# A change to a kernel

A Trainium2 kernel in Tile for eight cores. Each change is traced through the code before it is run; then its result is given, and at the end why.

## The inputs

From the reference program:

~~~python
kernel_name = 'mk_xattn_seq_d2_seqx_r8_20038a'
~~~

The reference program's inputs, by name, type and shape, before any split over the cores:

~~~text
x: bfloat16 [64, 64, 256]
ctx_2048: bfloat16 [64, 64, 256]
L0_xattn_Wg: bfloat16 [32, 64]
L0_xattn_bg: bfloat16 [32]
L0_xattn_Wtheta: bfloat16 [32, 64]
L0_xattn_btheta: bfloat16 [32]
L0_xattn_Wphi: bfloat16 [32, 64]
L0_xattn_bphi: bfloat16 [32]
L0_xattn_Wz: bfloat16 [64, 32]
L0_xattn_bz: bfloat16 [64]
L0_xattn_gamma: bfloat16 [64]
L0_xattn_beta: bfloat16 [64]
L1_xattn_ln1_w: bfloat16 [256]
L1_xattn_ln1_b: bfloat16 [256]
L1_xattn_ln2_w: bfloat16 [256]
L1_xattn_ln2_b: bfloat16 [256]
L1_xattn_maa_x: bfloat16 [256]
L1_xattn_maa_w1: bfloat16 [256, 160]
L1_xattn_maa_w2: bfloat16 [5, 32, 256]
L1_xattn_maa_stack: bfloat16 [5, 256]
L1_xattn_time_decay: bfloat16 [256]
L1_xattn_decay_w1: bfloat16 [256, 64]
L1_xattn_decay_w2: bfloat16 [64, 256]
L1_xattn_faaaa: bfloat16 [32, 8]
L1_xattn_Wr: bfloat16 [256, 256]
L1_xattn_Wk: bfloat16 [256, 256]
L1_xattn_Wv: bfloat16 [256, 256]
L1_xattn_Wg: bfloat16 [256, 256]
L1_xattn_Wo: bfloat16 [256, 256]
L1_xattn_gn_w: bfloat16 [256]
L1_xattn_gn_b: bfloat16 [256]
L1_xattn_ffn_maa_k: bfloat16 [256]
L1_xattn_ffn_maa_r: bfloat16 [256]
L1_xattn_ffn_Wk: bfloat16 [256, 256]
L1_xattn_ffn_Wr: bfloat16 [256, 256]
L1_xattn_ffn_Wv: bfloat16 [256, 256]
~~~

## The kernel

This version passes the check below.

~~~python
import ml_dtypes
import numpy as np
import concourse.bass as bass
from concourse import mybir
from concourse.kernels.custom_comms.operand import get_peer_info
from concourse.libnrt import PhysicalAddress, logical_to_physical_core_id
ALU = mybir.AluOpType
AF = mybir.ActivationFunctionType
AX = mybir.AxisListType
BF = mybir.dt.bfloat16
F32 = mybir.dt.float32
B, C, CI, E = 8, 64, 32, 256
EPS = 1e-5
GROUPS = [list(range(8))]
def input_shard_spec():
    ranks = ("core_a", "core_b", "hbm")
    return {"x": (ranks, None, None), "ctx_2048": (ranks, None, None)}
def _constants():
    p = np.arange(128)
    ident = np.eye(128)
    blk = (p[:, None] // 8 == p[None, :] // 8).astype(np.float64)
    cols = {}
    parts = []
    at = 0
    def put(name, a):
        nonlocal at
        cols[name] = (at, at + a.shape[1])
        parts.append(a)
        at += a.shape[1]
    put("ident", ident)
    put("ones", np.ones((128, 128)))
    put("mean", np.full((128, 128), 1 / 256))
    put("ctr", ident - 1 / 256)
    put("nmean", np.full((128, 128), -1 / 256))
    put("blk", blk)
    put("blkm", blk / 8)
    put("c8", ident - blk / 8)
    for d in range(8):
        put(f"ce{d}", blk * ((p[None, :] % 8 == d) - 1 / 8))
    return np.concatenate(parts, 1).astype(ml_dtypes.bfloat16), cols
def kernel(tc, ins, outs):
    nc = tc.nc
    V, S, G, T = nc.vector, nc.scalar, nc.gpsimd, nc.tensor
    mm = T.matmul
    table, cols = _constants()
    ctab = nc.inline_tensor(table, name="ctab")
    L0 = lambda n: ins["L0_xattn_" + n]
    L1 = lambda n: ins["L1_xattn_" + n]
    with tc.sbuf_pool(name="w", bufs=1) as wp:
        qbc = lambda ap: ap.rearrange("p q (b c) -> p q b c", b=B)
        def ps(shape, dtype=F32):
            return pp.tile(shape, dtype, name="mm")
        def sb(name, shape, dtype=BF):
            return wp.tile(shape, dtype, name=name)
        w0 = tc.sbuf_pool(name="w0", bufs=1)
        t0 = tc.sbuf_pool(name="t0", bufs=2)
        w0p, tp = w0.__enter__(), t0.__enter__()
        def sb0(name, shape, dtype=BF):
            return w0p.tile(shape, dtype, name=name)
        xa = sb0("xa", [128, 4, E])
        ca = sb0("ca", [128, 4, E])
        wph = sb0("wph", [32, 2, 64])
        wth = sb0("wth", [32, 2, 64])
        wg0 = sb0("wg0", [32, 2, 64])
        bph = sb0("bph", [32, 1])
        wz = sb0("wz", [64, 32])
        con = sb("con", [128, table.shape[1]])
        K = lambda n: con[:, cols[n][0] : cols[n][1]]
        dup = lambda ap: ap.unsqueeze(1).to_broadcast([32, 2, 64])
        nc.sync.dma_start(out=wph[:], in_=dup(L0("Wphi")[:, :]))
        nc.scalar.dma_start(out=wth[:], in_=dup(L0("Wtheta")[:, :]))
        nc.sync.dma_start(out=ca[:], in_=ins["ctx_2048"].rearrange("b c e -> (b c) e").rearrange("(g p) e -> p g e", p=128))
        nc.scalar.dma_start(out=con[:, 0:256], in_=ctab[:, 0:256])
        nc.sync.dma_start(out=xa[:], in_=ins["x"].rearrange("b c e -> (b c) e").rearrange("(g p) e -> p g e", p=128))
        nc.scalar.dma_start(out=bph[:], in_=L0("bphi").rearrange("(a b) -> a b", b=1))
        nc.sync.dma_start(out=wz[:], in_=L0("Wz")[:, :])
        nc.scalar.dma_start(out=wg0[:], in_=dup(L0("Wg")[:, :]))
        wraw = {}
        for i, n in enumerate(("Wv", "Wk", "Wr", "Wg", "Wo", "ffn_Wk", "ffn_Wr", "ffn_Wv")):
            wraw[n] = sb("r_" + n, [128, 2, E])
            nc.sync.dma_start(out=wraw[n][:], in_=L1(n).rearrange("(k p) e -> p k e", p=128))
        amat = sb0("amat", [128, 2, 64])
        gmat = sb0("gmat", [128, 2, 64])
        gz = sb0("gz", [128, 4, 2, 2, 66])
        V.memset(amat[:], 0.0)
        V.memset(gmat[:], 0.0)
        G.memset(gz[:, :, :, :, 64:65], 1.0)
        S.preload_act_table_set("exp_and_others")
        vr = sb("vr", [32, E])
        names = ["ln1_w", "ln1_b", "ln2_w", "ln2_b", "maa_x", "time_decay", "gn_w", "gn_b", "ffn_maa_k", "ffn_maa_r"]
        row = {n: i for i, n in enumerate(names)}
        for n, i in row.items():
            G.dma_start(out=vr[i : i + 1, :], in_=L1(n).rearrange("(a e) -> a e", a=1))
        row["u"] = 10
        G.dma_start(out=vr[10:11, :], in_=L1("faaaa").rearrange("h s -> (h s)").rearrange("(a e) -> a e", a=1))
        row["stack"] = 11
        G.dma_start(out=vr[11:16, :], in_=L1("maa_stack")[:, :])
        for j in range(2):
            G.dma_start(out=vr[16 + 8 * j : 24 + 8 * j, :], in_=ins["ctx_2048"][:, j, :])
        gb = sb("gb", [128, 2, 64])
        G.dma_start(out=gb[:, 0], in_=L0("gamma").rearrange("(a e) -> a e", a=1).to_broadcast([128, 64]))
        G.dma_start(out=gb[:, 1], in_=L0("beta").rearrange("(a e) -> a e", a=1).to_broadcast([128, 64]))
        s0 = sb("s0", [128, 2, B, 8])
        for h in range(2):
            G.dma_start(
                out=s0[:, h],
                in_=ins["ctx_2048"]
                .rearrange("b c e -> b (c e)")[:, 512 + 1024 * h : 1536 + 1024 * h]
                .rearrange("b (p d) -> p b d", d=8),
            )
        w1 = sb("w1", [128, 2, 384])
        V.memset(w1[:].bitcast(F32), 0.0)
        w2 = sb("w2", [128, 3, E])
        V.memset(w2[:].bitcast(F32), 0.0)
        oneb = sb("oneb", [128, 1], F32)
        V.memset(oneb[:], 0.0)
        for half in range(2):
            V.memset(oneb[64 * half + 32 : 64 * half + 33], 30.0)
        for h in range(2):
            nc.sync.dma_start(
                out=w1[:, h, 0:320].rearrange("p (i k) -> p i k", k=64)[:, :, 0:32],
                in_=L1("maa_w1")[128 * h : 128 * h + 128, :].rearrange("p (i k) -> p i k", k=32),
            )
        for half in range(2):
            n = 3 - half
            nc.sync.dma_start(
                out=w2[64 * half : 64 * half + 32, 0:n, :],
                in_=L1("maa_w2")[half::2].rearrange("i k e -> k i e"),
            )
            nc.sync.dma_start(
                out=w2[64 * half + 32 : 64 * half + 33, 0:n, :], in_=L1("maa_stack")[half::2].unsqueeze(0),
            )
        dw1 = sb("dw1", [128, 2, 64])
        nc.sync.dma_start(out=dw1[:], in_=L1("decay_w1").rearrange("(h p) o -> p h o", h=2))
        dw2 = sb("dw2", [65, E])
        nc.sync.dma_start(out=dw2[64:65, :], in_=L1("time_decay").rearrange("(a e) -> a e", a=1))
        nc.sync.dma_start(out=dw2[0:64, :], in_=L1("decay_w2")[:, :])
        nc.sync.dma_start(out=con[:, 256:], in_=ctab[:, 256:])
        pp0 = tc.psum_pool(name="ps0", bufs=3)
        pq0 = pp0.__enter__()
        p0 = lambda tag, shape, bufs, dtype=F32: pq0.tile(shape, dtype, name=tag, bufs=bufs)
        idle = sb0("idle", [128, 512])
        V.memset(idle[:], 0.0)
        pwarm = p0("t", [128, 512], 2)
        for i in range(10):
            mm(pwarm[:], lhsT=idle[:, 0:128], rhs=idle[:], start=True, stop=True)
        pa = p0("f", [128, 66], 4)
        mm(pa[:, 0:64], lhsT=wph[:].rearrange("k a b -> k (a b)"), rhs=wth[:, 0], start=True, stop=True)
        mm(pa[:, 64:65], lhsT=wth[:].rearrange("k a b -> k (a b)"), rhs=bph[:], start=True, stop=True)
        for j in range(2):
            V.tensor_copy(amat[64 * j : 64 * j + 64, j], pa[64 * j : 64 * j + 64, 0:64])
        qb = sb("qb", [128, 1], F32)
        V.tensor_copy(qb[:], pa[:, 64:65])
        pz = p0("f", [32, 64], 4, BF)
        T.transpose(pz[:], wz[:], K("ident")[0:64, 0:64])
        wzt = sb0("wzt", [32, 64])
        V.tensor_copy(wzt[:], pz[:])
        pm = p0("f", [128, 64], 4)
        mm(pm[:], lhsT=wg0[:].rearrange("k a b -> k (a b)"), rhs=wzt[:].rearrange("k (c q) -> k q c", q=4), start=True, stop=True)
        for j in range(2):
            V.tensor_copy(gmat[64 * j : 64 * j + 64, j], pm[64 * j : 64 * j + 64, :])
        qts = [sb0(f"qt{i}", [128, 2, E]) for i in range(2)]
        for i in range(2):
            pq = p0("f", [128, 2, E], 4)
            mm(pq[:], lhsT=amat[:].rearrange("k a b -> k (a b)"), rhs=ca[:, 2 * i : 2 * i + 2, :], start=True, stop=True)
            S.activation(qts[i][:], pq[:], AF.Identity, bias=qb[:])
        def mix(n, w, i):
            width = w.shape[2]
            cur, prv = sb(f"mc_{n}", [128, 2, width]), sb(f"mp_{n}", [128, 2, width])
            for h in range(2):
                G.tensor_scalar(cur[:, h, 0:width], w[:, h], der[:, i, h : h + 1], None, ALU.mult)
                G.tensor_scalar(prv[:, h, 0:width], w[:, h], col(n, h), None, ALU.mult)
            mixed[n] = (cur, prv)
        wys = sb("wys", [128, 2, 2, 4, 2, 4, 16])
        pstat = p0("stat", [1, 256], 1)
        pairs = B // 2
        pfs, ets = {}, {}
        def scores(g):
            pf = [p0("f", [128, 2, E], 4) for _ in range(2)]
            for h in range(2):
                for bb in range(2):
                    hp = slice(64 * bb, 64 * bb + 64)
                    mm(pf[bb][:, h], lhsT=qts[g // 2][hp, g % 2, h * 128 : h * 128 + 128], rhs=xa[hp, g, :], start=True, stop=True)
                    pfs[g, bb] = pf[bb]
        def top(g, bb):
            nm = tp.tile([128, 2], F32, name="nm", bufs=4)
            V.tensor_reduce(nm[:], pfs[g, bb][:], AX.X, ALU.max, negate=True)
            return nm
        def expo(g, bb, nm):
            et = tp.tile([128, 2, E], BF, name="et", bufs=4)
            for h in range(2):
                S.activation(et[:, h], pfs[g, bb][:, h], AF.Exp, bias=nm[:, h : h + 1])
            ets[g, bb] = et
        def values(g):
            pg = p0("t", [128, 2, 2, 128], 2)
            for gg in range(2):
                for jh in range(2):
                    mm(pg[:, gg, jh], lhsT=xa[:, g + gg, jh * 128 : jh * 128 + 128],
                       rhs=gmat[:].rearrange("k a b -> k (a b)"), start=True, stop=True)
            S.copy(gz[:, g : g + 2].rearrange("p g j b l -> p (g j) b l")[:, :, :, 0:64],
                   pg[:].rearrange("p g j (b l) -> p (g j) b l", b=2))
        def turned(g, bb):
            pt = p0("t", [128, 2, E], 2, BF)
            for jh in range(2):
                for ih in range(2):
                    T.transpose(pt[:, jh, ih * 128 : ih * 128 + 128], ets[g, bb][:, ih, jh * 128 : jh * 128 + 128], K("ident"))
            return pt
        def stats(g):
            pair = wys[:, g // 2].rearrange("p s q h b c -> p s q h (b c)")[:, :, :, :, 32 * (g % 2) : 32 * (g % 2) + 32]
            for h in range(2):
                mm(pstat[:], lhsT=K("ones")[:, 0:1], rhs=pair[:, :, :, h].rearrange("p s q n -> p (s q) n"),
                   start=g + h == 0, stop=g + h == 4)
        scores(0)
        nms = [top(0, bb) for bb in range(2)]
        values(0)
        for bb in range(2):
            expo(0, bb, nms[bb])
        scores(1)
        mixed = {}
        for g in range(pairs):
            nxt = g + 1 < pairs
            if g == 1:
                values(2)
            etts = []
            for bb in range(2):
                pt = turned(g, bb)
                if nxt:
                    nm = top(g + 1, bb)
                ett = tp.tile([128, 2, E], BF, name="ett", bufs=3)
                V.tensor_copy(ett[:], pt[:])
                etts.append(ett)
                if nxt:
                    expo(g + 1, bb, nm)
            pw = p0("w", [128, 2, 2, 65], 1)
            for bb in range(2):
                for ih in range(2):
                    for jh in range(2):
                        mm(pw[:, bb, ih, :], lhsT=etts[bb][:, jh, ih * 128 : ih * 128 + 128], rhs=gz[:, g, jh, bb, 0:65],
                           start=jh == 0, stop=jh == 1)
            if g + 2 < pairs:
                scores(g + 2)
            rc = tp.tile([128, 2, 2, 1], F32, name="rc")
            V.reciprocal(rc[:], pw[:, :, :, 64:65])
            for bb in range(2):
                V.tensor_tensor(
                    wys[:, g // 2, 0, :, :, 2 * (g % 2) + bb, :],
                    pw[:, bb, :, 0:64].rearrange("p h (q c) -> p q h c", q=4),
                    rc[:, bb].unsqueeze(1).to_broadcast([128, 4, 2, 16]), ALU.mult,
                )
            pair = wys[:, g // 2].rearrange("p s q h b c -> p s q h (b c)")[:, :, :, :, 32 * (g % 2) : 32 * (g % 2) + 32]
            S.activation(pair[:, 1], pair[:, 0], AF.Square)
            if g:
                stats(g - 1)
            if g == 1:
                vec = sb("vec", [128, 2, 32], F32)
                vst = sb("vst", [128, 2, 2, B])
                for h in range(2):
                    pv = p0("t", [128, 32], 2, BF)
                    T.transpose(pv[:], vr[:, h * 128 : h * 128 + 128], K("ident")[0:32, 0:32])
                    S.copy(vec[:, h], pv[:])
                    S.copy(vst[:, h].rearrange("p j b -> p (j b)"), pv[:, 16:32])
                col = lambda n, h, i=0: vec[:, h, row[n] + i : row[n] + i + 1]
                der = sb("der", [128, 5, 2], F32)
                for i, n in enumerate(("maa_x", "ffn_maa_k", "ffn_maa_r")):
                    G.tensor_scalar(der[:, i], vec[:, :, row[n]], -1.0, 1.0, ALU.mult, ALU.add)
                for i, n in enumerate(("gn_w", "gn_b")):
                    G.tensor_scalar(der[:, 3 + i], vec[:, :, row[n]], 0.5, None, ALU.mult)
                mix("maa_x", w1, 0)
                lnb = sb("lnb", [128, 2, 2])
                for i, n in enumerate(("ln2_b", "ln1_b")):
                    G.tensor_copy(lnb[:, i], vec[:, :, row[n]])
                    for h in range(2):
                        G.tensor_scalar(vst[:, h, i], vst[:, h, i], col(n, h), None, ALU.subtract)
                lnb2 = lnb[:, 0]
                b1x = sb("b1x", [128, 4, 2, 64])
                G.tensor_copy(b1x[:], lnb[:, 1].unsqueeze(1).unsqueeze(3).to_broadcast([128, 4, 2, 64]))
                blku = sb("blku", [128, 2, 128])
                for h in range(2):
                    G.tensor_scalar(blku[:, h], K("blk"), col("u", h), None, ALU.mult)
        stats(pairs - 1)
        epst = sb("epst", [128, 1], F32)
        G.memset(epst[:], EPS)
        onef = sb("onef", [8, 128], F32)
        G.memset(onef[:], 1.0 / (64 * 256))
        stat = sb("stat", [1, 8, 16], F32)
        V.tensor_reduce(stat[:], pstat[:].rearrange("p (m b c) -> p m c b", b=2, c=16), AX.X, ALU.add)
        every = sb("every", [8, 128], F32)
        spare = sb("spare", [1, 4], F32)
        S.activation(spare[:, 0:1], stat[:, 0, 0:1], AF.Abs_reciprocal_sqrt, bias=epst[0:1])
        with tc.collective(replica_groups=GROUPS, shared_outs=[every[:]], sems=1) as cc:
            (recv,) = cc.sems
            inc = cc.remote_dma_broadcast_einops(every[:], stat[:].rearrange("p m c -> p (m c)"), remote_sem=recv, repeat="R p f -> S (R p) f")
            cc.wait_inc(recv, inc, acquire=[every[:]])
        pp0.__exit__(None, None, None)
        psl = tc.psum_pool(name="ps", bufs=6)
        pp = psl.__enter__()
        wt = {}
        def turn(n, eng, scale=None):
            wt[n] = sb("t_" + n, [128, 2, E])
            pw = ps([128, 2, E], BF)
            for h in range(2):
                for k in range(2):
                    T.transpose(pw[:, h, k * 128 : k * 128 + 128], wraw[n][:, k, h * 128 : h * 128 + 128], K("ident"))
            if scale is not None:
                S.activation(wt[n][:], pw[:], AF.Copy, scale=scale)
            else:
                (V.tensor_copy if eng is V else S.copy)(wt[n][:], pw[:])
        xt = sb("xt", [128, 2, 4, 2, 64])
        for g in range(2):
            px = ps([128, 2, 256], BF)
            for h in range(2):
                for i in range(2):
                    T.transpose(px[:, h, i * 128 : i * 128 + 128], xa[:, 2 * g + i, h * 128 : h * 128 + 128], K("ident"))
            S.copy(xt[:, g], px[:].rearrange("p h (n q) -> p q h n", q=4))
        pcs = [pp.tile([128, 2, 256], F32, name="patt", bufs=2) for _ in range(2)]
        def centre(g, src, first):
            for h in range(2):
                mm(pcs[g][:, h], lhsT=K("ctr"), rhs=src[:, :, h], start=first and h == 0, stop=False)
                mm(pcs[g][:, h], lhsT=K("nmean"), rhs=src[:, :, 1 - h], start=False, stop=not first and h == 1)
        perm = lambda ap: ap.rearrange("p (c q) -> p q c", q=4)
        gexp = sb("gexp", [128, 4, 8, 16])
        G.tensor_copy(gexp[:], perm(gb[:, 0]).unsqueeze(2).to_broadcast([128, 4, 8, 16]))
        wyg = sb("wyg", [128, 2, 512])
        for n in ("Wv", "Wk"):
            turn(n, V)
        for g in range(2):
            V.tensor_tensor(wyg[:, g], wys[:, g, 0].rearrange("p q h b c -> p (q h b c)"),
                            gexp[:].rearrange("p q a c -> p (q a c)"), ALU.mult)
        for n in ("Wr", "Wg"):
            turn(n, V)
        pst = ps([128, 2, 64])
        mm(pst[:].rearrange("p s l -> p (s l)"), lhsT=onef[:], rhs=every[:], start=True, stop=True)
        pb = ps([128, 3])
        for o in range(3):
            for h in range(2):
                mm(pb[:, o : o + 1], lhsT=w1[:, h, 128 * o : 128 * o + 128], rhs=lnb[:, 1, h : h + 1], start=h == 0, stop=h == 1)
        for g in range(2):
            centre(g, xt[:, g], True)
        thb = sb("thb", [128, 3], F32)
        V.tensor_tensor(thb[:], pb[:], oneb[:].to_broadcast([128, 3]), ALU.add)
        mean, msq, var = (sb(f"bn{i}", [128, 64], F32) for i in range(3))
        v4 = lambda ap: ap.rearrange("p (q c) -> p q c", q=4)
        S.activation(msq[:], pst[:, 0], AF.Square)
        V.tensor_tensor(var[:], pst[:, 1], msq[:], ALU.subtract)
        rse = sb("rse", [128, 4, 8, 16])
        S.activation(rse[:], v4(var[:]).unsqueeze(2).to_broadcast([128, 4, 8, 16]), AF.Abs_reciprocal_sqrt, bias=epst[:])
        sh = sb("sh", [128, 3, 4, 16])
        S.copy(sh[:, 0], v4(pst[:, 0]))
        G.tensor_tensor(sh[:, 1], sh[:, 0], perm(gb[:, 0]), ALU.mult)
        G.tensor_tensor(sh[:, 2], sh[:, 1], rse[:, :, 0], ALU.mult)
        G.tensor_tensor(sh[:, 1], perm(gb[:, 1]), sh[:, 2], ALU.subtract)
        t0.__exit__(None, None, None)
        w0.__exit__(None, None, None)
        tpl = tc.sbuf_pool(name="t", bufs=1)
        tp = tpl.__enter__()
        vdram = nc.dram_tensor("vdram", [2, 128, 512], BF)
        fl = lambda ap: ap.rearrange("p q h n -> p (q h n)")
        tds, w4s = [], []
        for g in range(2):
            w4 = sb(f"w4{g}", [128, 4, 8, 16], F32)
            G.memset(w4[:, :, :, 0:1], 0.0)
            w4s.append(w4)
            td = sb(f"td{g}", [65, 4, 64])
            G.memset(td[64:65], 1.0)
            tds.append(td)
        fins = [sb(f"fin{g}", [128, 2, E]) for g in range(2)]
        def late_weights():
            turn("ffn_Wk", S)
            turn("ffn_Wr", S)
            for i, n in ((1, "k"), (2, "r")):
                cur, prv = sb(f"mc_{n}", [128, 2, E]), sb(f"mp_{n}", [128, 2, E])
                w, name = wt["ffn_W" + n], "ffn_maa_" + n
                for h in range(2):
                    S.activation(cur[:, h], w[:, h], AF.Copy, scale=der[:, i, h : h + 1])
                    S.activation(prv[:, h], w[:, h], AF.Copy, scale=col(name, h))
                mixed[name] = (cur, prv)
            turn("Wo", S)
            turn("ffn_Wv", S, 0.5)
            pw = ps([128, 2, E])
            for h in range(2):
                for o in range(2):
                    for k in range(2):
                        mm(pw[:, h, o * 128 : o * 128 + 128], lhsT=wraw["Wo"][:, k, h * 128 : h * 128 + 128],
                           rhs=K("ctr" if k == o else "nmean"), start=k == 0, stop=k == 1)
            S.copy(woc[:], pw[:])
            pb = ps([128, 2])
            for h in range(2):
                for k in range(2):
                    mm(pb[:, h : h + 1], lhsT=wt["ffn_Wk"][:, k, h * 128 : h * 128 + 128], rhs=lnb2[:, k : k + 1], start=k == 0, stop=k == 1)
            S.copy(kb[:], pb[:])
        kb = sb("kb", [128, 2], F32)
        woc = sb("woc", [128, 2, E])
        LOOP = ("ad", "sd", "rsd")
        def one(g):
            def t(name, shape, dtype=BF):
                return tp.tile(shape, dtype, name=f"{name}_{g}", bufs=2 if name in LOOP else 1)
            def rstd(parts, w, n):
                pvar = ps([128, n])
                for i, sq in enumerate(parts):
                    mm(pvar[:], lhsT=w, rhs=sq, start=i == 0, stop=i == len(parts) - 1)
                rs = t("rs", [128, n])
                S.activation(rs[:], pvar[:], AF.Abs_reciprocal_sqrt, bias=epst[:])
                return rs
            zs = t("zs", [128, 4, 2, 64])
            V.tensor_tensor(fl(zs[:]), wyg[:, g], rse[:].rearrange("p q a c -> p (q a c)"), ALU.mult)
            pc = pcs[g]
            centre(g, zs, False)
            yield
            sq = t("sq", [128, 2, 256])
            S.activation(sq[:], pc[:], AF.Square)
            us = t("un", [128, 2, 256])
            for h in range(2):
                V.tensor_scalar(us[:, h], pc[:, h], col("ln1_w", h), None, ALU.mult)
            rs = rstd([sq[:, 0], sq[:, 1]], K("mean"), 256)
            zc = t("zc", [128, 2, 256])
            S.copy(zc[:], pc[:])
            xp = t("xp", [128, 5, 2, 64])
            V.tensor_tensor(
                xp[:, 1:5].rearrange("p q h n -> p h q n"), us[:].rearrange("p h (q n) -> p h q n", q=4),
                rs[:].rearrange("p (q n) -> p q n", q=4).unsqueeze(1).to_broadcast([128, 2, 4, 64]), ALU.mult,
            )
            blocks = xp[:].rearrange("p q h (b c) -> p q (h b) c", b=4)
            V.tensor_copy(
                xp[:, 0].rearrange("p h (b c) -> p h b c", b=4)[:, :, :, 0:1],
                vst[:, :, 1, 4 * g : 4 * g + 4].unsqueeze(3),
            )
            V.tensor_copy(blocks[:, 0, :, 1:16], blocks[:, 4, :, 0:15])
            cur, prv = xp[:, 1:5], xp[:, 0:4]
            sx = t("sx", [128, 4, 2, 64])
            V.tensor_tensor(fl(sx[:]), fl(prv), fl(cur), ALU.subtract)
            xn = t("xn", [128, 4, 2, 64])
            G.tensor_tensor(fl(xn[:]), fl(cur), fl(b1x[:]), ALU.add)
            z = t("z", [128, 2, 4, 64])
            G.tensor_tensor(
                zs[:].rearrange("p q h (b c) -> p q (h b) c", b=4), zs[:].rearrange("p q h (b c) -> p q (h b) c", b=4),
                sh[:, 1].unsqueeze(2).to_broadcast([128, 4, 8, 16]), ALU.add,
            )
            G.tensor_tensor(z[:].rearrange("p h q n -> p q h n"), zs[:], xt[:, g], ALU.add)
            zf = lambda h: z[:, h].rearrange("p q n -> p (q n)")
            if g == 1:
                S.activation(spare[:, 2:3], rs[0:1, 0:1], AF.Exp)
            yield
            wc, wpv = mixed["maa_x"]
            th = t("th", [128, 3, 256])
            for a, b in ((1, 3), (0, 1)):
                pth = ps([128, b - a, 256])
                for o in range(a, b):
                    oo = slice(128 * o, 128 * o + 128)
                    for h in range(2):
                        mm(pth[:, o - a], lhsT=wc[:, h, oo], rhs=cur[:, :, h], start=h == 0, stop=False)
                    for h in range(2):
                        mm(pth[:, o - a], lhsT=wpv[:, h, oo], rhs=prv[:, :, h], start=False, stop=h == 1)
                for o in range(a, b):
                    S.activation(th[:, o], pth[:, o - a], AF.Tanh, bias=thb[:, o : o + 1])
            def mixed_inputs(which):
                pys = []
                for i, *_ in which:
                    py = ps([128, 4, 2, 64])
                    strip = slice(64 * (i % 2), 64 * (i % 2) + 64)
                    for h in range(2):
                        mm(py[:, :, h], lhsT=w2[strip, i // 2, h * 128 : h * 128 + 128], rhs=th[strip, i // 2], start=True, stop=True)
                    pys.append(py)
                out = []
                for (i, via, eng), py in zip(which, pys):
                    y = t(f"y{i}", [128, 4, 2, 64])
                    if via is S:
                        S.copy(y[:], py[:])
                        V.tensor_tensor(fl(y[:]), fl(y[:]), fl(sx[:]), ALU.mult)
                    else:
                        V.tensor_tensor(fl(y[:]), fl(py[:]), fl(sx[:]), ALU.mult)
                    if eng is None:
                        out.append(y)
                        continue
                    x5 = t(f"x5{i}", [128, 4, 2, 64])
                    eng.tensor_tensor(fl(x5[:]), fl(y[:]), fl(xn[:]), ALU.add)
                    out.append(x5)
                return out
            def project(x5, n):
                po = ps([128, 4, 2, 64])
                for h in range(2):
                    for k in range(2):
                        mm(po[:, :, h], lhsT=wt[n][:, k, h * 128 : h * 128 + 128], rhs=x5[:, :, k], start=k == 0, stop=k == 1)
                return po
            yield
            x5v, yw = mixed_inputs(((2, V, V), (1, S, None)))
            yield
            vt = t("vt", [128, 4, 2, 64])
            S.copy(vt[:], project(x5v, "Wv")[:])
            nc.scalar.dma_start(out=vdram[g], in_=fl(vt[:]))
            vrep = t("vrep", [128, 8, 512])
            src = vdram[g].rearrange("(h d) t -> h d t", d=8)
            for i in range(2):
                nc.sync.dma_start(
                    out=vrep[:, 4 * i : 4 * i + 4],
                    in_=src[:, 4 * i : 4 * i + 4].unsqueeze(1).to_broadcast([16, 8, 4, 512]),
                )
            pd = ps([64, 4, 64])
            for i, q in enumerate((3, 0, 2, 1)):
                for x in (xn, yw):
                    for k in range(2):
                        mm(pd[:, i], lhsT=dw1[:, k, :], rhs=x[:, q, k], start=x is xn and k == 0, stop=x is yw and k == 1)
            td = tds[g]
            S.activation(td[0:64].rearrange("p q n -> p (q n)"), pd[:].rearrange("p q n -> p (q n)"), AF.Tanh)
            x5k, x5r = mixed_inputs(((0, S, V), (3, S, G)))
            yield
            pe = ps([128, 4, 2, 64])
            for h in range(2):
                mm(pe[:, :, h], lhsT=dw2[:, h * 128 : h * 128 + 128], rhs=td[:], start=True, stop=True)
            ex = t("ex", [128, 10, 128])
            S.activation(
                ex[:, 2:10].rearrange("p (a b) n -> p a b n", a=2)[:, :, 0:2],
                pe[:].rearrange("p (a b) h n -> p a b (h n)", a=2), AF.Exp,
            )
            kt_ = t("kt", [128, 4, 2, 64])
            S.copy(kt_[:], project(x5k, "Wk")[:])
            V.tensor_tensor(ex[:, 1:5:3], ex[:, 2:4], ex[:, 6:8], ALU.add)
            V.tensor_tensor(ex[:, 8], ex[:, 6], ex[:, 7], ALU.add)
            V.tensor_tensor(ex[:, 0:6:5], ex[:, 2:4], ex[:, 8].unsqueeze(1).to_broadcast([128, 2, 128]), ALU.add)
            e4 = t("e4", [128, 8, 16])
            V.tensor_tensor(e4[:].rearrange("p a c -> p (a c)"), ex[:, 1], ex[:, 4], ALU.add)
            dc = t("dc", [128, 9, 128])
            S.activation(dc[:, 0:3], ex[:, 0:3], AF.Exp, scale=-1.0)
            w4 = w4s[g]
            S.activation(w4[:, :, :, 1:16], e4[:, :, 0:15].unsqueeze(1).to_broadcast([128, 4, 8, 15]), AF.Exp, scale=-1.0)
            S.activation(dc[:, 3:9], ex[:, 3:9], AF.Exp, scale=-1.0)
            q128 = lambda x: x[:].rearrange("p q h n -> p q (h n)")
            kv, vv = q128(kt_), q128(vt)
            kd = t("kd", [128, 4, 128])
            G.tensor_copy(kd[:, 3], kv[:, 3])
            V.tensor_tensor(kd[:, 0:3], kv[:, 0:3], dc[:, 0:3], ALU.mult)
            kdf = kd[:].rearrange("p q n -> p (q n)")
            def outer(i):
                ad = t("ad", [128, 4, 4, 128])
                for j in range(2):
                    V.tensor_tensor(
                        ad[:, 2 * j : 2 * j + 2].rearrange("p d q n -> p d (q n)"), vrep[:, 4 * i + 2 * j : 4 * i + 2 * j + 2],
                        kdf.unsqueeze(1).to_broadcast([128, 2, 512]), ALU.mult,
                    )
                pu = ps([128, 4, 8, 16])
                for q in range(4):
                    mm(pu[:, :, :, 1:16], lhsT=K("ident"),
                       rhs=ad[:, :, q].rearrange("p d (a c) -> p d a c", c=16)[:, :, :, 0:15], start=q == 0, stop=q == 3)
                mm(pu[:, :, :, 0].rearrange("p d (h b) -> p d h b", h=2), lhsT=K("ident"),
                   rhs=s0[:, :, 4 * g : 4 * g + 4, 4 * i : 4 * i + 4].rearrange("p h b d -> p d h b"), start=True, stop=True)
                return pu
            def scan(pu):
                sd = t("sd", [128, 4, 128])
                V.tensor_tensor_scan(
                    sd[:].rearrange("p d n -> p (d n)"), w4[:].rearrange("p d a c -> p (d a c)"),
                    pu[:].rearrange("p d a c -> p (d a c)"), 0.0, ALU.mult, ALU.add,
                )
                return sd
            yield
            rt_ = t("rt", [128, 4, 2, 64])
            S.copy(rt_[:], project(x5r, "Wr")[:])
            rv = q128(rt_)
            (x5g,) = mixed_inputs(((4, S, G),))
            yield
            pu0 = outer(0)
            yield
            rd = t("rd", [128, 4, 128])
            G.tensor_copy(rd[:, 0], rv[:, 0])
            V.tensor_tensor(rd[:, 1:4], rv[:, 1:4], dc[:, 3:6], ALU.mult)
            lag = [t(f"lag{l}", [128, 4 - l, 128]) for l in range(4)]
            V.tensor_tensor(lag[0][:], rv, kv, ALU.mult)
            V.tensor_tensor(lag[1][:], rv[:, 1:4], kv[:, 0:3], ALU.mult)
            G.tensor_tensor(lag[2][:], rv[:, 2:4], kv[:, 0:2], ALU.mult)
            for i in range(2):
                G.tensor_tensor(lag[2][:, i], lag[2][:, i], dc[:, 7 - i], ALU.mult)
            G.tensor_tensor(lag[3][:, 0], rv[:, 3], kv[:, 0], ALU.mult)
            G.tensor_tensor(lag[3][:, 0], lag[3][:, 0], dc[:, 8], ALU.mult)
            sds = [scan(pu0)]
            yield
            po = project(x5g, "Wg")
            tg = t("tg", [128, 4, 2, 64])
            S.activation(tg[:], po[:], AF.Tanh, scale=0.5)
            gs = t("gs", [128, 4, 2, 64])
            V.scalar_tensor_tensor(fl(gs[:]), fl(tg[:]), 1.0, fl(po[:]), ALU.add, ALU.mult)
            gw, gbt = t("y4", [128, 4, 2, 64]), t("gbt", [128, 2, 4, 64])
            pu1 = outer(1)
            if g == 1:
                S.activation(spare[:, 1:2], tg[0:1, 0, 0, 0:1], AF.Abs_reciprocal_sqrt, bias=epst[0:1])
            yield
            patt = pp.tile([128, 4, 128], F32, name="patt", bufs=2)
            for l in range(4):
                pl = ps([128, 4 - l, 128])
                if l:
                    mm(pl[:], lhsT=K("blk"), rhs=lag[l][:], start=True, stop=True)
                else:
                    for h in range(2):
                        hs = slice(64 * h, 64 * h + 64)
                        mm(pl[:, :, hs], lhsT=blku[:, h], rhs=lag[0][:, :, hs], start=True, stop=True)
                lv = t(f"lv{l}", [128, 4 - l, 128])
                if l < 2:
                    S.copy(lv[:], pl[:])
                    V.tensor_tensor(lv[:], lv[:], vv[:, 0 : 4 - l], ALU.mult)
                else:
                    V.tensor_tensor(lv[:], pl[:], vv[:, 0 : 4 - l], ALU.mult)
                mm(patt[:, l:4], lhsT=K("c8"), rhs=lv[:], start=l == 0, stop=False)
            sds.append(scan(pu1))
            yield
            for i in range(2):
                sd = sds[i]
                r2 = t("rsd", [128, 2, 4, 128])
                V.tensor_tensor(r2[:], rd[:].unsqueeze(1).to_broadcast([128, 2, 4, 128]),
                                sd[:, 0:2].unsqueeze(2).to_broadcast([128, 2, 4, 128]), ALU.mult)
                rest = []
                for j, eng in ((2, G), (3, V)):
                    r1 = t(f"rs{j}", [128, 4, 128])
                    eng.tensor_tensor(r1[:], rd[:], sd[:, j].unsqueeze(1).to_broadcast([128, 4, 128]), ALU.mult)
                    rest.append(r1)
                for j, rhs in ((0, r2[:, 0]), (1, r2[:, 1]), (3, rest[1][:]), (2, rest[0][:])):
                    mm(patt[:], lhsT=K(f"ce{4 * i + j}"), rhs=rhs, start=False, stop=i == 1 and j == 2)
                if i == 0:
                    yield
            for h in range(2):
                S.activation(gw[:, :, h], gs[:, :, h], AF.Copy, scale=der[:, 3, h : h + 1])
                S.activation(gbt[:, h], gs[:, :, h], AF.Copy, scale=der[:, 4, h : h + 1])
            yield
            pa2 = patt[:].rearrange("p q n -> p (q n)")
            sq = t("sq", [128, 2, 256])
            ga, ag = t("y3", [128, 4, 2, 64]), t("ag", [128, 2, 4, 64])
            halves = [slice(256 * i, 256 * i + 256) for i in range(2)]
            for c in halves:
                S.activation(sq[:, c.start // 256], pa2[:, c], AF.Square)
            V.tensor_tensor(fl(ga[:]), pa2, fl(gw[:]), ALU.mult)
            pvs = []
            for c in halves:
                pv = ps([128, 256])
                mm(pv[:], lhsT=K("blkm"), rhs=sq[:, c.start // 256], start=True, stop=True)
                pvs.append(pv)
            flat = lambda x, k: x[:, k].rearrange("p q n -> p (q n)")
            px = ps([128, 2, 256])
            for h in range(2):
                hs = slice(h * 128, h * 128 + 128)
                mm(px[:, h], lhsT=K("ident"), rhs=zc[:, h], start=h == 0, stop=False)
                for k in range(2):
                    mm(px[:, h], lhsT=woc[:, k, hs], rhs=flat(gbt, k), start=False, stop=False)
            yield
            for i in range(2):
                rs = t(f"rg{i}", [128, 256])
                S.activation(rs[:], pvs[i][:], AF.Abs_reciprocal_sqrt, bias=epst[:])
                V.tensor_tensor(
                    ag[:, :, 2 * i : 2 * i + 2].rearrange("p h q n -> p q h n"), ga[:, 2 * i : 2 * i + 2],
                    rs[:].rearrange("p (q h n) -> p q h n", q=2, h=2), ALU.mult,
                )
            yield
            for h in range(2):
                for k in range(2):
                    mm(px[:, h], lhsT=woc[:, k, h * 128 : h * 128 + 128], rhs=flat(ag, k), start=False, stop=h + k == 2)
            sq = t("sq", [128, 2, 256])
            S.activation(sq[:], px[:], AF.Square)
            us = t("un", [128, 2, 256])
            for h in range(2):
                V.tensor_scalar(us[:, h], px[:, h], col("ln2_w", h), None, ALU.mult)
            pv = ps([128, 256])
            for h in range(2):
                mm(pv[:], lhsT=K("mean"), rhs=sq[:, h], start=h == 0, stop=h == 1)
            tok = lambda ap, j: ap[:, 128 * j : 128 * j + 128]
            agf = t("x53", [128, 4, 2, 64])[:].rearrange("p (a b) h n -> p a b h n", a=2).rearrange("p a b h n -> p a (b h n)").rearrange("p a (q n) -> p a q n", q=4)
            G.tensor_tensor(agf, ag[:], gbt[:], ALU.add)
            as_tok = lambda x: x[:].rearrange("p (j b) h n -> p j (b h n)", j=2)
            p2b = as_tok(t("y0", [128, 4, 2, 64]))
            rs = t("rs", [128, 256])
            S.activation(rs[:], pv[:], AF.Abs_reciprocal_sqrt, bias=epst[:])
            if g == 1:
                S.activation(spare[:, 3:4], rs[0:1, 0:1], AF.Tanh)
            yield
            xp2 = t("xp2", [128, 2, 5, 64])
            xf = xp2[:].rearrange("p h q n -> p h (q n)")
            V.tensor_tensor(xf[:, :, 64:320], us[:], rs[:].unsqueeze(1).to_broadcast([128, 2, 256]), ALU.mult)
            b2 = xp2[:].rearrange("p h q (b c) -> p h q b c", b=4)
            V.tensor_copy(b2[:, :, 0, :, 0:1], vst[:, :, 0, 4 * g : 4 * g + 4].unsqueeze(3))
            V.tensor_copy(b2[:, :, 0, :, 1:16], b2[:, :, 4, :, 0:15])
            cur2 = lambda h: xf[:, h, 64:320]
            prv2 = lambda h: xf[:, h, 0:256]
            yield
            kc, kp = mixed["ffn_maa_k"]
            kk = t("kk", [128, 2, 256])
            for h in range(2):
                pk = ps([128, 256])
                hs = slice(h * 128, h * 128 + 128)
                for k in range(2):
                    mm(pk[:], lhsT=kc[:, k, hs], rhs=cur2(k), start=k == 0, stop=False)
                for k in range(2):
                    mm(pk[:], lhsT=kp[:, k, hs], rhs=prv2(k), start=False, stop=k == 1)
                S.activation(kk[:, h], pk[:], AF.Relu, bias=kb[:, h : h + 1])
                V.tensor_tensor(kk[:, h], kk[:, h], kk[:, h], ALU.mult)
            yield
            p2x = ps([128, 2, E])
            for j in range(2):
                for k in range(2):
                    mm(p2x[:, j, k * 128 : k * 128 + 128], lhsT=tok(zf(k), j), rhs=K("ident"), start=j + k == 0, stop=False)
                for k in range(2):
                    mm(p2x[:, j], lhsT=tok(flat(agf, k), j), rhs=wt["Wo"][:, k, :], start=False, stop=j + k == 2)
            S.copy(p2b, p2x[:])
            rc_, rp_ = mixed["ffn_maa_r"]
            tr = as_tok(t("y1", [128, 4, 2, 64]))
            for j in range(2):
                pr = ps([128, E])
                for k in range(2):
                    mm(pr[:], lhsT=lnb2[:, k : k + 1].to_broadcast([128, 128]), rhs=wt["ffn_Wr"][:, k, :], start=k == 0, stop=False)
                    mm(pr[:], lhsT=tok(cur2(k), j), rhs=rc_[:, k, :], start=False, stop=False)
                    mm(pr[:], lhsT=tok(prv2(k), j), rhs=rp_[:, k, :], start=False, stop=k == 1)
                S.activation(tr[:, j], pr[:], AF.Tanh, scale=0.5)
            yield
            fin = fins[g]
            uu = as_tok(t("y2", [128, 4, 2, 64]))
            for j in range(2):
                pf = ps([128, E])
                for k in range(2):
                    mm(pf[:], lhsT=tok(kk[:, k], j), rhs=wt["ffn_Wv"][:, k, :], start=k == 0, stop=k == 1)
                V.scalar_tensor_tensor(uu[:, j], tr[:, j], 1.0, pf[:], ALU.add, ALU.mult)
                V.tensor_tensor(fin[:, j], uu[:, j], p2b[:, j], ALU.add)
        runs = [one(0), one(1)]
        order = [0, 1, 0, 1] + [0] * 2 + [0, 1] * 16 + [1] * 2
        for at, g in enumerate(order):
            next(runs[g], None)
            if at == 22:
                late_weights()
        allf = [tp.tile([128, 8, 2 * E], BF, name=f"allf{g}") for g in range(2)]
        orow = outs[0].rearrange("b l e -> (b l) e").rearrange("(r g n t q) e -> g q t n r e", r=8, g=2, t=2, q=2)
        with tc.collective(replica_groups=GROUPS, shared_outs=[a[:] for a in allf], sems=2) as cc:
            for arm in tc.SwitchCoreId([mybir.EngineType.Pool, mybir.EngineType.SP], n=128):
                rank = arm.logical % 8
                first = arm.logical - rank
                peers = [PhysicalAddress.from_phys(logical_to_physical_core_id(first + r)) for r in range(8)]
                to = get_peer_info(arm.pa, peers[0])
                total = sum(get_peer_info(p, peers[0]).peer_dma_mask.bit_count() for p in peers)
                for g in range(2):
                    cc.remote_dma(
                        allf[g][:, rank], fins[g][:].rearrange("p t e -> p (t e)"), remote_sem=cc.sems[g],
                        pid=to.peer_pid, routing_id=to.peer_routing_id, dma_engine_mask=to.peer_dma_mask,
                    )
                if rank == 0:
                    for g in range(2):
                        cc.wait_inc(cc.sems[g], total, acquire=[allf[g][:]])
                        for q in range(2):
                            for i in range(2):
                                nc.sync.dma_start(
                                    out=orow[g, q, i], in_=allf[g][64 * q : 64 * q + 64, :, i * E : i * E + E],
                                )
        psl.__exit__(None, None, None)
        tpl.__exit__(None, None, None)
~~~

## The check

Each version is built for the chip and then run in the instruction-level simulator with its race detector on. The run must end, and the outputs must be finite and agree with the reference within bounds. A version can fail by a data race, a semaphore race, a deadlock, NaN or inf, wrong values, a read of memory that it has not written, or a refusal by the build. The simulator fills memory that was never written with NaN and refuses most reads of bytes that still belong to an earlier tile. Tile gives a tile its slot at its first write; tiles of one tag take their slots in the order in which the code first writes them, while other ready work may be reordered; a deadlock over slots is found when the kernel is built.

## Change 1, to the kernel above

~~~diff
--- before.py
+++ after.py
@@ -713,10 +713,10 @@
                 V.scalar_tensor_tensor(uu[:, j], tr[:, j], 1.0, pf[:], ALU.add, ALU.mult)
                 V.tensor_tensor(fin[:, j], uu[:, j], p2b[:, j], ALU.add)
         runs = [one(0), one(1)]
-        order = [0, 1, 0, 1] + [0] * 2 + [0, 1] * 16 + [1] * 2
+        order = [0, 1, 0, 1] + [0] * 6 + [0, 1] * 12 + [1] * 6
         for at, g in enumerate(order):
             next(runs[g], None)
-            if at == 22:
+            if at == 14:
                 late_weights()
         allf = [tp.tile([128, 8, 2 * E], BF, name=f"allf{g}") for g in range(2)]
         orow = outs[0].rearrange("b l e -> (b l) e").rearrange("(r g n t q) e -> g q t n r e", r=8, g=2, t=2, q=2)
~~~

### Trace

1. Hunk, line one: `order` becomes `[0, 1, 0, 1] + [0] * 6 + [0, 1] * 12 + [1] * 6`, which alters how the generators `one(0)` and `one(1)` are interleaved. It touches the code order of first writes in the shared PSUM tags `mm` (6 banks) and `patt` (2 banks). Line two: `late_weights()` moves from position 22 to 14. It writes `wt["ffn_Wk"]`, `wt["ffn_Wr"]`, `wt["Wo"]`, `wt["ffn_Wv"]`, the two late `mixed` entries, `woc` and `kb`. No shape or semaphore changes.

2. Does each generator still run to its end? Counting the `yield` lines that execute in `one` gives 19: the one inside the `i == 0` branch runs once. That makes 20 segments, numbered 0 to 19. The new list gives run 0 2+6+12 = 20 steps and run 1 2+12+6 = 20 steps. Each `fins[g]` is therefore complete before the collective is traced.

3. Schedule. Positions 0 to 3 run segments 0 and 1 of both. Positions 4 to 9 run segments 2 to 7 of run 0. Pair p (0 to 11) runs segment 8+p of run 0, then segment 2+p of run 1. The tail runs segments 14 to 19 of run 1. The lead grows from two segments to six.

4. Does `late_weights()` come before every reader, and after its own inputs? Position 14 is pair 2's first half, right after segment 10 of run 0; run 1 has finished segment 3. The first reader of `woc` is segment 13, through `lhsT=woc[:, k, hs]`, at pair 5. `mixed["ffn_maa_k"]` and `kb` are read in segment 17, `wt["Wo"]` in 18, `wt["ffn_Wv"]` in 19. All follow. Its inputs `wraw`, `der`, `vec`, `lnb2` and `con` are written before the generators start, and `kb`/`woc` are bound before the loop. No name or byte is read early.

5. Tag `patt`, 2 slots. First writes go `pcs[0]`, `pcs[1]`, then run 0's `patt` (segment 10, pair 2), then run 1's (segment 10, pair 8). Could a new `patt` wait on a `pcs` whose reads come later? The last read of `pcs[g]` is `S.copy(zc[:], pc[:])` in segment 1, and both runs pass segment 1 by position 3. Both slots can be freed before either new tile is needed.

6. Tag `mm`, 6 slots. Tiles held across a yield are `pu0` (segments 7 to 8), `pu1` (9 to 10), the two `pvs` (13 to 14) and `px` (13 to 15).
   - Position 9: run 0 leaves `pu0` held, and the next step, segment 8, scans it.
   - Pair 1: run 0 holds `pu1`; run 1's segment 3 adds two `py`, total 3.
   - Position 14: `scan(pu1)` is already issued, so nothing is held from either run; `late_weights` uses one tile at a time.
   - Pair 5: run 0 holds `pvs` and `px` (3); run 1's segment 7 adds `pu0`, total 4.
   - Pair 6: both `pvs` are read; `px` and run 1's `pu0` remain.
   - Pair 7: run 0's segment 15 has `px`, `pv` and run 1's status of `pu0` already scanned; run 1's segment 9 then takes `po` and `pu1`.
   - Pair 11: run 0's `pf` tiles, then run 1's `pvs` and `px`, 3 held.
   - Tail: run 1 alone.
   The peak is 4 held tiles, with short-lived ones beside them, never more than 6. In code order every holder's last reader is reachable without a later `mm` slot, so no cycle of slots appears.

7. SBUF tags inside `one` carry `_{g}` in `name=f"{name}_{g}"`. Reuse such as `y4` for `gw`, `y3` for `ga` and `x53` for `agf` is therefore ordered only within one run, whose internal order is untouched. `sd` keeps 2 slots for two scans per run.

8. Could the two runs collide in DRAM or shared scratch? `vdram[g]` uses disjoint halves, and the write-then-read order within each g is unchanged. `spare` columns 1 to 3 are written only for g == 1 and feed nothing afterwards. `tds`, `w4s` and `fins` are indexed by g.

9. Activation functions now alternate differently on ScalarE. The Trainium skill (ScalarE: Activation LUTs) says the compiler places a table load before each activation needing one, so this costs time only.

10. Accumulation groups keep their own banks: live tiles never share a bank, and each group's first matmul and its order inside a segment are as before.

11. Weighing: no fault was found. The riskiest access is run 0's read of `woc` in segment 13, closed by `if at == 14:`, three pairs earlier; the slot count peaks below its limit. The forecast is a pass.

Verdict before the run: it passes the check (chance of passing: 95 in 100).

### Result

The version passed the check.

## Why change 1 passed

A near version read memory that it had not written, or went out of bounds:

~~~text
concourse.bass_interp.WorkerFailure: Worker process crashed during simulation: 1 (exit code 1), 2 (exit code 1), 3 (exit code 1), 4 (exit code 1), 5 (exit code 1), 6 (exit code 1), 7 (exit code 1), 8 (exit code 1)
Worker 1 raised RuntimeError: Attempt to read data for sbuf tensor woc_567 (id: 99) accessed memory that's uninitialized
(The other workers' errors are in this exception's `raised`, and on stderr.)
~~~

From that version to this one:

~~~diff
--- before.py
+++ after.py
@@ -717,5 +717,5 @@
         for at, g in enumerate(order):
             next(runs[g], None)
-            if at == 26:
+            if at == 14:
                 late_weights()
         allf = [tp.tile([128, 8, 2 * E], BF, name=f"allf{g}") for g in range(2)]
~~~

The easiest place to break was where `late_weights()` falls in the new order. Tile takes dependencies in the order the code traces accesses, so a read traced before its write does not wait for it.

`woc` is written only by `S.copy(woc[:], pw[:])` in `late_weights()`. Its first reader is `mm(px[:, h], lhsT=woc[:, k, hs], ...)` in segment 13 of run 0. With `[0] * 6` ahead of the pairs, run 0's segment 8+p is at position 10+2p, so segment 13 is at position 20. `if at == 14:` traces the copy after position 14, run 0's segment 10.

The near version has `if at == 26:`, after run 0's segment 16. Run 0 traces both of its `woc` uses, at positions 20 and 24 (segments 13 and 15), before the copy. Its message names `woc_567` as "uninitialized". `kb` and the late `mixed` entries, none of them read before position 28, would still be in time, which fits that message naming `woc`.

In the passing kernel segment 13 of run 0 was at position 24, so `if at == 22:` was early enough. Keeping 22 with the new order would also be too late, since 20 comes first; that was not run.

The slots hold too: at most 4 `mm` tiles are held across yields, against 6.

The trace in hindsight. Step 4 decided it: it places `late_weights()` after run 0's segment 10 and the first `woc` read in segment 13, pair 5, which is position 20. The recount agrees: 19 yields, 20 segments per run, a lead that grows from two segments to six, and 4 `mm` tiles held after position 21 (two `pvs`, `px`, run 1's `pu0`). The pass shows that the build found no slot cycle and that the detector reported nothing in this order. It does not settle the timing on a chip. No step rested on left-out lines.

To carry over. When a change reorders interleaved generators and also moves a one-time setup call, work out the position of the first reader of each buffer that the setup writes, and check that the call is traced before the earliest one.
